# A change to a kernel

A Trainium2 kernel in Tile. Each change is traced through the code before it is run; then its result is given, and at the end why.

## The inputs

From the reference program:

~~~python
kernel_name = 'mk_adj_resnorm_d2_adj_256_4a4ca0'
~~~

The reference program's inputs, by name, type and shape:

~~~text
x: float32 [64, 256, 256]
adj: float32 [64, 256, 256]
L0_gnn_W: float32 [256, 256]
L0_gnn_b: float32 [256]
L0_gnn_alpha: float32 [1]
L1_gnn_w_se: float32 [3, 256]
L1_gnn_b_se: float32 [3]
L1_gnn_conv1_w: float32 [256, 256, 1]
L1_gnn_bn1_g: float32 [256]
L1_gnn_bn1_b: float32 [256]
L1_gnn_bn1_m: float32 [256]
L1_gnn_bn1_v: float32 [256]
L1_gnn_conv2_w: float32 [256, 256, 17]
L1_gnn_bn2_g: float32 [256]
L1_gnn_bn2_b: float32 [256]
L1_gnn_bn2_m: float32 [256]
L1_gnn_bn2_v: float32 [256]
L1_gnn_w_msg: float32 [256, 256]
L1_gnn_b_msg: float32 [256]
L1_gnn_w_ih: float32 [768, 512]
L1_gnn_b_ih: float32 [768]
L1_gnn_w_hh: float32 [768, 256]
L1_gnn_b_hh: float32 [768]
~~~

## The kernel

This version passes the check below.

~~~python
import math
from contextlib import ExitStack
import concourse.bass as bass
import concourse.tile as tile
from concourse import mybir
from concourse.masks import make_identity
from concourse._compat import with_exitstack
F32 = mybir.dt.float32
AF = mybir.ActivationFunctionType
ALU = mybir.AluOpType
AX = mybir.AxisListType
P = 128
LN_EPS = 1e-5
BN_EPS = 1e-5
MIN_ALPHA = 1e-10
def bcast_rows(v, n, rows=P):
    return bass.AP(tensor=v.tensor, offset=v.offset, ap=[[0, rows], [1, n]])
@with_exitstack
def kernel_body(
    ctx: ExitStack,
    tc: tile.TileContext,
    x: bass.AP,
    adj: bass.AP,
    w0T: bass.AP,
    b0: bass.AP,
    alpha: bass.AP,
    w_seT: bass.AP,
    b_se: bass.AP,
    conv1T: bass.AP,
    bn1_g: bass.AP,
    bn1_b: bass.AP,
    bn1_m: bass.AP,
    bn1_v: bass.AP,
    conv2T: bass.AP,
    bn2_g: bass.AP,
    bn2_b: bass.AP,
    bn2_m: bass.AP,
    bn2_v: bass.AP,
    w_msgT: bass.AP,
    b_msg: bass.AP,
    w_ihT: bass.AP,
    b_ih: bass.AP,
    w_hhT: bass.AP,
    b_hh: bass.AP,
    out: bass.AP,
):
    nc = tc.nc
    B, N, D = x.shape
    TAPS = conv2T.shape[1]
    PAD = TAPS // 2
    NSE = w_seT.shape[1]
    NCH = N // P
    DCH = D // P
    FL, NT = 48, 32
    GT = N // NT
    Q = P // GT
    NQ = B // Q
    assert N == 256 and D == 256 and B % Q == 0 and TAPS == FL - NT + 1 and FL == 3 * NT // 2
    const = ctx.enter_context(tc.tile_pool(name="const", bufs=1))
    dram = ctx.enter_context(tc.tile_pool(name="dram", bufs=1, space=bass.MemoryType.DRAM))
    ps = ctx.enter_context(tc.tile_pool(name="ps", bufs=4, space=bass.MemoryType.PSUM))
    psacc = ctx.enter_context(tc.tile_pool(name="psacc", bufs=4, space=bass.MemoryType.PSUM))
    loads = ctx.enter_context(tc.tile_pool(name="loads", bufs=2))
    work = ctx.enter_context(tc.tile_pool(name="work", bufs=2))
    freq = ctx.enter_context(tc.tile_pool(name="freq", bufs=1))
    small = ctx.enter_context(tc.tile_pool(name="small", bufs=4))
    def bank(name):
        return ps.tile([P, 512], F32, tag="bank", name=name)
    def accbank(name):
        return psacc.tile([P, 512], F32, tag="acc", name=name)
    xin, ain = {}, {}
    def load(g):
        if g >= B:
            return
        ain[g] = loads.tile([P, NCH, N], F32, name="adj_t")
        nc.sync.dma_start(ain[g], adj[g].rearrange("(c p) m -> p c m", p=P))
        xin[g] = loads.tile([P, NCH, D], F32, name="x_t")
        nc.sync.dma_start(xin[g], x[g].rearrange("(c p) f -> p c f", p=P))
    w0 = const.tile([P, DCH, D], F32)
    b0_t = const.tile([P, D], F32)
    wc1 = const.tile([P, DCH, D + NSE], F32)
    bc1 = const.tile([P, D + NSE], F32)
    wmsg = const.tile([P, DCH, D], F32)
    bmsg_t = const.tile([P, D], F32)
    alpha_t = const.tile([P, 1], F32)
    load(0)
    nc.sync.dma_start(alpha_t, bcast_rows(alpha, 1))
    load(1)
    nc.scalar.dma_start(w0, w0T.rearrange("(k p) o -> p k o", p=P))
    nc.scalar.dma_start(b0_t, bcast_rows(b0, D))
    nc.scalar.dma_start(wc1[:, :, :D], conv1T.rearrange("(k p) o -> p k o", p=P))
    nc.scalar.dma_start(wc1[:, :, D:], w_seT.rearrange("(k p) o -> p k o", p=P))
    nc.scalar.dma_start(wmsg, w_msgT.rearrange("(k p) o -> p k o", p=P))
    ident = const.tile([P, P], F32)
    make_identity(nc, ident)
    neg_half = const.tile([P, 4], F32)
    nc.vector.memset(neg_half, -0.5)
    nc.vector.tensor_scalar(alpha_t, alpha_t, MIN_ALPHA, None, op0=ALU.max)
    scols = const.tile([P, NCH, P], F32, name="scols")
    nc.gpsimd.memset(scols, 0.0)
    for c in (NSE, 32 + NSE):
        nc.gpsimd.memset(scols[:, :, c : c + 1], 1.0)
    HALF = 3 * DCH // 2
    wrz = const.tile([P, 7, HALF, D], F32)
    B11, B21, B22, T1, T2, T3, T4 = range(7)
    wn = const.tile([P, 3 * DCH, D], F32)
    brz_t = const.tile([P, 2, D], F32)
    bn_t = const.tile([P, 2, D], F32)
    bn2_bias = const.tile([P, DCH], F32)
    def batch_norms(pool):
        vectors = pool.tile([16, P], F32, name="bn_in")
        for i, a in enumerate((bn1_g, bn2_g, bn1_b, bn2_b, bn1_m, bn2_m, bn1_v, bn2_v)):
            nc.sync.dma_start(vectors[2 * i : 2 * i + 2], a.rearrange("(c p) -> c p", p=P))
        scale = pool.tile([P, D], F32, name="scale")
        yield
        p = bank("p_bn")
        nc.tensor.transpose(p[:, :16], vectors, ident[:16, :16])
        cols = pool.tile([P, 4, 4], F32, name="bn")
        nc.vector.tensor_copy(cols.rearrange("p i n -> p (i n)"), p[:, :16])
        g, b, m, v = (cols[:, i, :] for i in range(4))
        nc.vector.tensor_scalar(v, v, BN_EPS, None, op0=ALU.add)
        nc.gpsimd.tensor_tensor(v, v, neg_half, op=ALU.pow)
        nc.vector.tensor_mul(g, g, v)
        nc.vector.tensor_mul(m, m, g)
        nc.vector.tensor_sub(b, b, m)
        nc.vector.tensor_copy(bn2_bias, b[:, 2:4])
        ones = pool.tile([P, P], F32, name="ones")
        nc.vector.memset(ones, 1.0)
        rows = [bank("p_norm") for _ in range(2)]
        for i, col in enumerate((g[:, 0:1], g[:, 1:2], b[:, 0:1], b[:, 1:2], g[:, 2:3], g[:, 3:4])):
            diagonal = pool.tile([P, P], F32, name="diagonal", bufs=2)
            nc.vector.tensor_scalar(diagonal, ident, col, None, op0=ALU.mult)
            nc.tensor.matmul(rows[i // 4][:, i % 4 * P : (i % 4 + 1) * P], ones, diagonal, start=True, stop=True)
        nc.scalar.activation(scale, rows[1][:, :D], AF.Copy, scale=2.0 / FL)
        nc.vector.tensor_mul(
            wc1[:, :, :D], wc1[:, :, :D], rows[0][:, :D].unsqueeze(1).to_broadcast([P, DCH, D])
        )
        nc.vector.tensor_copy(bc1[:, :D], rows[0][:, D:])
        yield scale
    FREQ = tuple(3 * k for k in (-4, 2, -6, 1, 5, -7, -3)) + tuple(3 * k + 1 for k in (*range(8), *range(-8, 0)))
    NF = len(FREQ)
    RE = (1, 4, 6, 8, 9, 10, 11) + tuple(range(16, 32))
    IM = (3, 5, 7, 12, 13, 14, 15) + tuple(range(32, 48))
    NU = NF + 1
    GC = 5
    GW = 52
    NPARTS = 13
    KT = GC * TAPS
    TR = 16
    fm_rows = 2 * P + NT
    fm0 = P - PAD
    fm = dram.tile([fm_rows, FL], F32, name="fm")
    ud = [dram.tile([NU * GC, GW, D], F32, name=f"ud{i}") for i in range(3)]
    fwd = const.tile([P, GT // 2 + 2, FL], F32)
    DFT_W = {}
    def tables(pool):
        period = pool.tile([1, 25 * FL], F32, name="period")
        for k in range(FL):
            nc.vector.memset(period[:, k::FL], math.cos(2 * math.pi * k / FL))
        def wave(f, sine, n):
            first = 0 if not sine else (3 * FL // 4 if f > 0 else FL // 4)
            return period[:, first : first + abs(f) * (n - 1) + 1 : abs(f)]
        fwd_row = pool.tile([1, FL, FL], F32, name="fwd_row")
        w_row = pool.tile([1, TAPS, 2, NU], F32, name="w_row")
        zeros = pool.tile([NT, FL * fm_rows // NT], F32, name="zeros")
        nc.gpsimd.memset(zeros, 0.0)
        nc.gpsimd.dma_start(fm.rearrange("(p r) f -> p (r f)", p=NT), zeros)
        for r in range(2):
            nc.vector.memset(w_row[:, :, r, NF], (0.5, 1.0)[r])
        nc.vector.memset(w_row[:, 1::2, 1, NF], 0.0)
        for n, f in enumerate(FREQ):
            nc.vector.tensor_copy(w_row[:, :, 0, n], wave(f, False, TAPS))
            nc.vector.tensor_copy(w_row[:, :, 1, n], wave(f, True, TAPS))
        wd = dram.tile([TAPS, 2 * NU], F32, name="wd")
        nc.sync.dma_start(wd.unsqueeze(0), w_row.rearrange("p t h n -> p t (h n)"))
        wt = pool.tile([KT, 2 * NU], F32, name="wt")
        for c in range(GC):
            nc.sync.dma_start(wt[c * TR : (c + 1) * TR], wd[:TR])
        nc.sync.dma_start(wt[GC * TR :], bcast_rows(wd[TR], 2 * NU, GC))
        mask = pool.tile([KT, GC], F32, name="mask")
        dft_w = DFT_W[0] = pool.tile([KT, 2, NU, GC], F32, name="dft_w")
        nc.vector.tensor_reduce(
            mask, ident[:KT, : GC * TR].rearrange("p (c t) -> p c t", c=GC), AX.X, ALU.add
        )
        nc.vector.tensor_add(mask, mask, ident[:KT, GC * TR : KT])
        nc.vector.tensor_mul(
            dft_w.rearrange("p h n c -> p (h n) c"), wt.unsqueeze(2).to_broadcast([KT, 2 * NU, GC]),
            mask.unsqueeze(1).to_broadcast([KT, 2 * NU, GC]),
        )
        for r in range(2):
            nc.vector.memset(fwd_row[:, :, 2 * r], 1.0)
        nc.vector.memset(fwd_row[:, 1::2, 2], -1.0)
        for n, f in enumerate(FREQ):
            nc.vector.tensor_copy(fwd_row[:, :, RE[n]], wave(f, False, FL))
            nc.vector.tensor_copy(fwd_row[:, :, IM[n]], wave(-f, True, FL))
        nc.sync.dma_start(fm[fm0 : fm0 + FL].unsqueeze(0), fwd_row)
        for j in range(GT // 2 + 2):
            first = fm0 + PAD - NT * (j - 1)
            nc.sync.dma_start(fwd[:, j, :], fm[first : first + P])
    TAPS_OF = {}
    def load_taps(pool, n):
        if n == NPARTS:
            return
        ng = GW // NPARTS
        tp = TAPS_OF[n] = pool.tile([KT, ng, D], F32, name="taps", bufs=2)
        def taps(c, t, count, step):
            channel = min(c * GW + n * ng, D - ng)
            return bass.AP(
                tensor=conv2T.tensor, offset=conv2T.offset + (channel * TAPS + t) * D,
                ap=[[step * D, count], [TAPS * D, ng], [1, D]],
            )
        for c in range(GC):
            nc.sync.dma_start(tp[c * TR : (c + 1) * TR], taps(c, 0, TR, 1))
        nc.sync.dma_start(tp[GC * TR : KT - 1], taps(0, TR, GC - 1, GW * TAPS))
        nc.sync.dma_start(tp[KT - 1 :], taps(GC - 1, TR, 1, 1))
    def weights(pool, n, scale):
        ng = GW // NPARTS
        load_taps(pool, n + 1)
        tp = TAPS_OF.pop(n)
        nc.vector.tensor_mul(tp, tp, scale[:KT].unsqueeze(1).to_broadcast([KT, ng, D]))
        m = NU * GC
        us = [pool.tile([m, ng, D], F32, name=f"u_set{i}", bufs=2) for i in range(4)]
        for i in range(2):
            for j in range(0, ng, 2):
                p = accbank("p_u").rearrange("p (g o) -> p g o", g=2)
                for h in range(2):
                    nc.tensor.matmul(
                        p[:m, h], DFT_W[0][:, i].rearrange("p n c -> p (n c)"), tp[:, j + h], start=True, stop=True
                    )
                nc.scalar.copy(us[i][:, j : j + 2], p[:m])
            if i == 1:
                nc.vector.tensor_sub(us[3], us[1], us[0])
                nc.gpsimd.tensor_tensor(us[2], us[0], us[1], op=ALU.add)
                for d, u in zip(ud, (us[0], us[3], us[2])):
                    nc.gpsimd.dma_start(d[:, n * ng : (n + 1) * ng], u)
            yield
    def layernorm(y, engine, eps=LN_EPS):
        chunks = range(y.shape[1])
        st = small.tile([P, NCH, nc.vector.BN_STATS_DIM], F32, name="ln_st")
        mv = small.tile([P, NCH, nc.vector.BN_AGGR_DIM], F32, name="ln_mv")
        rs = small.tile([P, NCH], F32, name="ln_rs")
        for c in chunks:
            nc.vector.bn_stats(st[:, c, :], y[:, c, :])
            nc.vector.bn_aggr(mv[:, c, :], st[:, c, :])
        nc.vector.tensor_scalar(rs[:, : len(chunks)], mv[:, : len(chunks), 1], eps, None, op0=ALU.add)
        nc.gpsimd.tensor_tensor(rs[:, : len(chunks)], rs[:, : len(chunks)], neg_half[:, : len(chunks)], op=ALU.pow)
        if engine is nc.vector:
            for c in chunks:
                nc.vector.tensor_scalar(
                    y[:, c, :], y[:, c, :], mv[:, c, 0:1], rs[:, c : c + 1], op0=ALU.subtract, op1=ALU.mult
                )
        else:
            mr = small.tile([P, NCH], F32, name="ln_mr")
            nc.vector.scalar_tensor_tensor(mr[:, : len(chunks)], mv[:, : len(chunks), 0], -1.0, rs[:, : len(chunks)], op0=ALU.mult, op1=ALU.mult)
            for c in chunks:
                nc.scalar.activation(
                    y[:, c, :], y[:, c, :], AF.Identity, bias=mr[:, c : c + 1], scale=rs[:, c : c + 1]
                )
    xc_d = [dram.tile([Q, N, D], F32, name=f"xc_d{q}") for q in range(NQ)]
    x1_d = [dram.tile([Q, N, D], F32, name=f"x1_d{q}") for q in range(NQ)]
    xn_d = [dram.tile([P, 2 * DCH, N], F32, name=f"xn_d{g}") for g in range(B)]
    ADJT, DIS, XB, X1, XN, MSG, AT = {}, {}, {}, {}, {}, {}, {}
    def layer0(g):
        a_t, x_t = ain.pop(g), xin.pop(g)
        adjT = work.tile([P, NCH, 3, P], F32, name="adjT", bufs=3)
        ADJT[g] = adjT
        deg = small.tile([P, NCH], F32, name="deg")
        if g < 2:
            nc.vector.tensor_reduce(deg, a_t, AX.X, ALU.add)
        else:
            for c in range(NCH):
                nc.scalar.activation(adjT[:, c, 0:2, :].rearrange("p n q -> p (n q)"), a_t[:, c, :], AF.Copy, accum_out=deg[:, c : c + 1])
        nc.vector.scalar_tensor_tensor(deg, deg, 0.0, deg, op0=ALU.is_equal, op1=ALU.add)
        dis = small.tile([P, NCH], F32, name="dis")
        nc.gpsimd.tensor_tensor(dis, deg, neg_half[:, :NCH], op=ALU.pow)
        adeg = small.tile([P, NCH], F32, name="adeg")
        nc.vector.tensor_scalar(adeg, deg, alpha_t, None, op0=ALU.mult)
        p = bank("p_adjT").rearrange("p (c n) -> p c n", c=NCH)
        for mc in range(NCH):
            for c in range(NCH):
                nc.tensor.transpose(p[:, mc, c * P : (c + 1) * P], a_t[:, c, mc * P : (mc + 1) * P], ident)
        nc.scalar.copy(adjT[:, :, 0:3:2, :], p.rearrange("p c (n q) -> p c n q", q=P))
        for mc in range(NCH):
            nc.vector.scalar_tensor_tensor(
                adjT[:, mc, 1, :], ident, adeg[:, mc : mc + 1], adjT[:, mc, 2 * mc, :],
                op0=ALU.mult, op1=ALU.add,
            )
        x1 = work.tile([P, NCH, D], F32, name="x1")
        X1[g] = x1
        for c in range(NCH):
            nc.scalar.activation(x1[:, c, :], x_t[:, c, :], AF.Copy, scale=dis[:, c : c + 1])
        nc.gpsimd.tensor_tensor(x_t, x_t, b0_t.unsqueeze(1).to_broadcast([P, NCH, D]), op=ALU.add)
        yield
        hT = work.tile([P, DCH, N], F32, name="hT", bufs=1)
        p = bank("p_hT").rearrange("p (k n) -> p k n", k=DCH)
        for k in range(DCH):
            for mc in range(NCH):
                nc.tensor.matmul(
                    p[:, k, :], x1[:, mc, k * P : (k + 1) * P],
                    adjT[:, mc, 1 - mc : 3 - mc, :].rearrange("p n q -> p (n q)"),
                    start=mc == 0, stop=mc == NCH - 1,
                )
        nc.scalar.copy(hT, p)
        yield
        p = bank("p_out0").rearrange("p (c o) -> p c o", c=NCH)
        for c in range(NCH):
            for k in range(DCH):
                nc.tensor.matmul(
                    p[:, c, :], hT[:, k, c * P : (c + 1) * P], w0[:, k, :], start=k == 0, stop=k == DCH - 1
                )
        for c in range(NCH):
            nc.vector.scalar_tensor_tensor(
                x1[:, c, :], p[:, c, :], dis[:, c : c + 1], x_t[:, c, :], op0=ALU.mult, op1=ALU.add
            )
        layernorm(x1, nc.scalar)
        nc.scalar.dma_start(x1_d[g // Q][g % Q].rearrange("(c p) d -> p c d", p=P), x1)
        yield
    def layer1(g, V, place):
        x1, adjT = X1.pop(g), ADJT.pop(g)
        xn = work.tile([P, 2 * DCH, N], F32, name="xn")
        x1T = xn[:, :DCH]
        p = bank("p_x1T").rearrange("p (k n) -> p k n", k=DCH)
        for k in range(DCH):
            for c in range(NCH):
                nc.tensor.transpose(p[:, k, c * P : (c + 1) * P], x1[:, c, k * P : (k + 1) * P], ident)
        nc.scalar.copy(x1T, p)
        yield
        h = work.tile([P, NCH, D + NSE], F32, name="h", bufs=1)
        for c in range(NCH):
            p = bank("p_conv1")[:, : D + NSE]
            for k in range(DCH):
                nc.tensor.matmul(
                    p, x1T[:, k, c * P : (c + 1) * P], wc1[:, k, :], start=k == 0, stop=k == DCH - 1
                )
            nc.vector.tensor_tensor(h[:, c, :], p, bc1, op=ALU.add)
        nc.scalar.activation(h[:, :, :D], h[:, :, :D], AF.Relu)
        s3 = h[:, :, D:]
        cols = scols.rearrange("p c (q r) -> p c q r", r=32)
        nc.vector.tensor_copy(cols[:, :, :, :NSE], s3.unsqueeze(2).to_broadcast([P, NCH, 4, NSE]))
        sq3 = small.tile([P, NCH, NSE], F32, name="sq3")
        nc.vector.scalar_tensor_tensor(sq3, s3, -1.0, s3, op0=ALU.mult, op1=ALU.mult)
        nsq = small.tile([P, NCH], F32, name="nsq")
        nc.vector.tensor_reduce(nsq, sq3, AX.X, ALU.add)
        nc.vector.tensor_scalar(
            cols[:, :, 2:4, NSE], nsq.unsqueeze(2).to_broadcast([P, NCH, 2]), 0.5, None, op0=ALU.mult
        )
        yield
        msg = work.tile([P, NCH, D], F32, name="msg", bufs=1)
        p = bank("p_msg").rearrange("p (c d) -> p c d", c=NCH)
        for c in range(NCH):
            for k in range(DCH):
                nc.tensor.matmul(
                    p[:, c, :], x1T[:, k, c * P : (c + 1) * P], wmsg[:, k, :], start=k == 0, stop=k == DCH - 1
                )
        nc.vector.tensor_tensor(msg, p, bmsg_t.unsqueeze(1).to_broadcast([P, NCH, D]), op=ALU.add)
        nc.scalar.activation(msg, msg, AF.Relu)
        yield
        mid = GT // 2
        for k in range(DCH):
            p = bank("p_dft")
            for c, t0, t1 in ((0, 0, mid + 1), (1, mid - 1, GT)):
                first = t0 + 1 - c * mid
                nc.tensor.matmul(
                    p[:, t0 * FL : t1 * FL], h[:, c, k * P : (k + 1) * P],
                    fwd[:, first : first + t1 - t0, :].rearrange("p t f -> p (t f)"),
                    start=c == 0, stop=True, skip_group_check=c == 1,
                )
            nc.scalar.copy(
                V[:, :, k, place * GT : (place + 1) * GT],
                p[:, : GT * FL].rearrange("p (t f) -> p f t", f=FL),
            )
        yield
        p = bank("p_rows")
        for c in range(NCH):
            nc.tensor.transpose(p[:, c * P : (c + 1) * P], scols[:, c, :], ident)
        dl = work.tile([64, N], F32, name="dist_l", bufs=1)
        nc.scalar.copy(dl, p[0:64, :N])
        dr = work.tile([64, N], F32, name="dist_r", bufs=1)
        nc.vector.tensor_copy(dr, p[64:P, :N])
        yield
        aT = work.tile([P, NCH, 2, P], F32, name="aT", bufs=1)
        for c in range(NCH):
            rows = slice(32 * c, 32 * c + 32)
            p = bank("p_dist")[:, :N]
            nc.tensor.matmul(p, dl[rows, c * P : (c + 1) * P], dr[rows, :], start=True, stop=True)
            nc.scalar.activation(aT[:, c].rearrange("p n q -> p (n q)"), p, AF.Exp, bias=nsq[:, c : c + 1], scale=2.0)
        nc.vector.tensor_mul(aT, aT, adjT[:, :, 0:3:2, :])
        yield
        p = bank("p_nmp").rearrange("p (k n) -> p k n", k=DCH)
        for k in range(DCH):
            for mc in range(NCH):
                nc.tensor.matmul(
                    p[:, k, :], msg[:, mc, k * P : (k + 1) * P], aT[:, mc].rearrange("p n q -> p (n q)"),
                    start=mc == 0, stop=mc == NCH - 1,
                )
        nc.scalar.copy(xn[:, DCH:], p)
        nc.scalar.dma_start(xn_d[g], xn)
        yield
    VM = freq.tile([P, FL, D], F32, name="VM")
    V, M = VM.rearrange("p f (k q) -> p f k q", k=DCH), VM
    def load_u(n, i):
        u = ustream.tile([P, DCH, D], F32, name="u")
        nc.sync.dma_start(
            u, ud[i][n * GC : (n + 1) * GC].rearrange("c g o -> (c g) o")[:D].rearrange("(k p) o -> p k o", p=P)
        )
        return u
    def product(p, j, v, u):
        for k in range(DCH):
            nc.tensor.matmul(p[:, j * D : (j + 1) * D], v[:, k, :], u[:, k, :], start=k == 0, stop=k == DCH - 1)
    def half(p):
        return p.rearrange("p (j o) -> p j o", j=2)
    PAIRS = [(0,), (1, 2), (3, 4), (5, 6)] + [(7 + i, 15 + i) for i in (0, 4, 1, 5, 2, 6, 3, 7)]
    STEPS = len(PAIRS)
    AB = {}
    def of_pair(T, at, step):
        first, last = at[PAIRS[step][0]], at[PAIRS[step][-1]]
        return T[:, first : last + 1 : max(last - first, 1)]
    def sums(step):
        AB[step] = freq.tile([P, 2, DCH, P], F32, name="ab", bufs=2)
        nc.vector.tensor_add(AB[step][:, : len(PAIRS[step])], of_pair(V, RE, step), of_pair(V, IM, step))
    def products(step):
        ab = AB.pop(step)
        if step + 1 < STEPS:
            sums(step + 1)
        if step == 0:
            p = accbank("p_real")
            for r in range(2):
                product(p, r, V[:, 2 * r], load_u(NF, r))
            nc.scalar.copy(M[:, 0:3:2, :], half(p))
            sub2(M[:, 0, :], M[:, 2, :])
            yield
        count = len(PAIRS[step])
        re, im = of_pair(M, RE, step), of_pair(M, IM, step)
        p = {}
        for t, v in ((1, of_pair(V, RE, step)), (0, ab), (2, of_pair(V, IM, step))):
            q = accbank(f"p_k{t}")
            for j, n in enumerate(PAIRS[step]):
                product(q, j, v[:, j], load_u(n, t))
            p[t] = half(q)[:, :count]
            if t == 0:
                nc.scalar.copy(re, p[0])
            elif t == 2:
                nc.vector.tensor_add(im, re, p[1])
                nc.vector.tensor_sub(re, re, p[2])
            yield
    def sub2(lo, hi):
        nc.vector.tensor_sub(hi, lo, hi)
        nc.vector.scalar_tensor_tensor(lo, lo, 2.0, hi, op0=ALU.mult, op1=ALU.subtract)
    def add2(lo, hi):
        nc.vector.tensor_add(hi, lo, hi)
        nc.vector.scalar_tensor_tensor(lo, lo, 2.0, hi, op0=ALU.mult, op1=ALU.subtract)
    def blocks(first, by, count=1):
        return bass.AP(
            tensor=M.tensor, offset=M.offset + first * D, ap=[list(M.ap[0]), [by * D, 2], [1, count * D]]
        )
    def four(re, im):
        by = im - re
        sub2(blocks(re, by, 2), blocks(re + 2, by, 2))
        sub2(blocks(re, by), blocks(re + 1, by))
        add2(M[:, re + 2, :], M[:, im + 3, :])
        sub2(M[:, im + 2, :], M[:, re + 3, :])
    stt = nc.vector.scalar_tensor_tensor
    def real_part(t, x, y, angle):
        c, s = math.cos(angle), math.sin(angle)
        if abs(c) >= abs(s):
            stt(t, y, -s / c, x, op0=ALU.mult, op1=ALU.add)
            return c
        stt(t, x, c / s, y, op0=ALU.mult, op1=ALU.subtract)
        return s
    def imaginary_part(t, x, y, angle):
        c, s = math.cos(angle), math.sin(angle)
        if abs(c) >= abs(s):
            stt(t, x, s / c, y, op0=ALU.mult, op1=ALU.add)
            return c
        stt(t, y, c / s, x, op0=ALU.mult, op1=ALU.add)
        return s
    def turned(re, im, angle):
        t = freq.tile([P, 2, D], F32, name="turn", bufs=3)
        x, y = M[:, re, :], M[:, im, :]
        real_part(t[:, int(re > im), :], x, y, angle)
        return imaginary_part(t[:, int(re < im), :], x, y, angle), t
    ORDER = (0, 2, 1, 3, 4, 6, 5, 7)
    def real_transform():
        sub2(M[:, 0:3:2, :], M[:, 1:4:2, :])
        yield
        sub2(M[:, 4:6, :].rearrange("p a o -> p (a o)"), M[:, 6:8, :].rearrange("p a o -> p (a o)"))
        add2(M[:, 6, :], M[:, 7, :])
        r = math.sqrt(0.5)
        for i, by in enumerate((-1.0, 1.0, -r, r)):
            stt(M[:, 4 + i, :], M[:, 4 + i, :], by, M[:, i, :], op0=ALU.mult, op1=ALU.add)
        stt(M[:, 0:4, :], M[:, 0:4, :], 2.0, M[:, 4:8, :], op0=ALU.mult, op1=ALU.subtract)
        yield
        four(8, 12)
        yield
        nc.vector.tensor_sub(M[:, 8, :], M[:, 0, :], M[:, 8, :])
        nc.vector.tensor_add(M[:, 12, :], M[:, 4, :], M[:, 12, :])
        for i, x, y in ((1, 9, 13), (2, 10, 14), (3, 15, 11)):
            angle = math.pi * ORDER[i] / 8
            t = freq.tile([P, 2, D], F32, name="turn", bufs=3)
            by = real_part(t[:, 0, :], M[:, x, :], M[:, y, :], angle)
            imaginary_part(t[:, 1, :], M[:, x, :], M[:, y, :], angle)
            stt(M[:, 8 + i, :], t[:, 0, :], -by, M[:, i, :], op0=ALU.mult, op1=ALU.add)
            stt(M[:, 12 + i, :], t[:, 1, :], by, M[:, 4 + i, :], op0=ALU.mult, op1=ALU.add)
            yield
        stt(M[:, 0:8, :], M[:, 0:8, :], 2.0, M[:, 8:16, :], op0=ALU.mult, op1=ALU.subtract)
        yield
    CR, CI = 16, 32
    def complex_begin(step):
        i = PAIRS[step][0] - 7
        sub2(blocks(CR + i, 16), blocks(CR + i + 8, 16))
        yield
        if i >= 4:
            i -= 4
            sub2(blocks(CR + i, 16), blocks(CR + i + 4, 16))
            yield
            add2(M[:, CR + 8 + i, :], M[:, CI + 12 + i, :])
            sub2(M[:, CI + 8 + i, :], M[:, CR + 12 + i, :])
            yield
    def four_turned(re, im, angle):
        by, low = abs(re - im), min(re, im)
        z = [blocks(low + i, by) for i in range(4)]
        c2, t2 = turned(re + 2, im + 2, 2 * angle)
        stt(z[2], t2, -c2, z[0], op0=ALU.mult, op1=ALU.add)
        stt(z[0], t2, c2, z[0], op0=ALU.mult, op1=ALU.add)
        yield
        c1, t1 = turned(re + 1, im + 1, angle)
        c3, t3 = turned(re + 3, im + 3, 3 * angle)
        stt(z[3], t3, -c3 / c1, t1, op0=ALU.mult, op1=ALU.add)
        stt(t1, t3, c3 / c1, t1, op0=ALU.mult, op1=ALU.add)
        stt(z[1], t1, -c1, z[0], op0=ALU.mult, op1=ALU.add)
        stt(z[0], t1, c1, z[0], op0=ALU.mult, op1=ALU.add)
        yield
        for lo, hi, by in ((re + 2, im + 3, c1), (im + 2, re + 3, -c1)):
            stt(M[:, hi, :], M[:, hi, :], by, M[:, lo, :], op0=ALU.mult, op1=ALU.add)
            stt(M[:, lo, :], M[:, lo, :], 2.0, M[:, hi, :], op0=ALU.mult, op1=ALU.subtract)
        yield
    def output(q, n, re, im):
        plain = M[:, n // 8 * 8 + ORDER.index(n % 8), :]
        x, y = M[:, re, :], M[:, im, :]
        t = freq.tile([P, 2, D], F32, name="turn", bufs=3)
        by = [real_part(t[:, j, :], x, y, 2 * math.pi * (n + 16 * j) / FL) for j in range(2)]
        low = min(re, im)
        for j in range(2):
            stt(M[:, low + 16 * j, :], t[:, j, :], by[j], plain, op0=ALU.mult, op1=ALU.add)
        nc.sync.dma_start(
            xc_d[q].rearrange("g (t a b) d -> (g t) a b d", a=2, b=16)[:, :, n, :], M[:, low : low + 17 : 16, :]
        )
    def complex_end(q):
        four(CR, CI)
        yield
        for outs in (((0, 0, 0), (8, 1, 0)), ((4, 2, 0), (12, 3, 1))):
            for n, i, exchanged in outs:
                output(q, n, (CR, CI)[exchanged] + i, (CI, CR)[exchanged] + i)
            yield
        add2(M[:, CR + 4 : CR + 6, :], M[:, CI + 6 : CI + 8, :])
        sub2(M[:, CI + 4 : CI + 6, :], M[:, CR + 6 : CR + 8, :])
        yield
        for n, re, im, angle in ((2, CR + 4, CI + 4, math.pi / 4), (6, CI + 6, CR + 6, 3 * math.pi / 4)):
            low = min(re, im)
            c, t = turned(re + 1, im + 1, angle)
            stt(blocks(low + 1, 16), t, -c, blocks(low, 16), op0=ALU.mult, op1=ALU.add)
            stt(blocks(low, 16), t, c, blocks(low, 16), op0=ALU.mult, op1=ALU.add)
            yield
            output(q, n, re, im)
            output(q, n + 8, re + 1, im + 1)
            yield
        for n, re, im, angle in ((1, CR + 8, CI + 8, math.pi / 8), (3, CI + 12, CR + 12, 3 * math.pi / 8)):
            yield from four_turned(re, im, angle)
            output(q, n, re, im)
            output(q, n + 8, re + 1, im + 1)
            yield
            output(q, n + 4, re + 2, im + 2)
            output(q, n + 12, im + 3, re + 3)
            yield
    GATE, CONV, SUMS = {}, {}, {}
    def load_conv(g):
        CONV[g] = gate.tile([P, NCH, D], F32, name="xc_g")
        nc.sync.dma_start(CONV[g], xc_d[g // Q][g % Q].rearrange("(c p) d -> p c d", p=P))
    def load_gate(g):
        x1 = gate.tile([P, NCH, D], F32, name="x1_g")
        nc.sync.dma_start(x1, x1_d[g // Q][g % Q].rearrange("(c p) d -> p c d", p=P))
        inputs = gate.tile([P, 3 * DCH, N], F32, name="inputs")
        nc.sync.dma_start(inputs[:, : 2 * DCH], xn_d[g])
        GATE[g] = x1, inputs
    def residual(g):
        nc.gpsimd.dma_start(
            CONV[g], x1_d[g // Q][g % Q].rearrange("(c p) d -> p c d", p=P), accum_op=ALU.add
        )
    def transposed(g):
        xc = CONV.pop(g)
        xcT = GATE[g][1][:, 2 * DCH :]
        p = bank("p_xcT").rearrange("p (k n) -> p k n", k=DCH)
        for k in range(DCH):
            for c in range(NCH):
                nc.tensor.transpose(p[:, k, c * P : (c + 1) * P], xc[:, c, k * P : (k + 1) * P], ident)
        for k in range(DCH):
            nc.scalar.activation(xcT[:, k], p[:, k], AF.Relu, bias=bn2_bias[:, k : k + 1])
    def halves(inputs):
        return [inputs[:, i * HALF : (i + 1) * HALF, c * P : (c + 1) * P] for c in range(2) for i in range(2)]
    def input_sums(g):
        A11, A12, A21, A22 = halves(GATE[g][1])
        S = SUMS[g] = gate.tile([P, 4, HALF, P], F32, name="sums", bufs=1)
        nc.gpsimd.tensor_tensor(S[:, 2], A11, A21, op=ALU.subtract)
        nc.gpsimd.tensor_tensor(S[:, 0], A21, A22, op=ALU.add)
        nc.gpsimd.tensor_tensor(S[:, 1], S[:, 0], A11, op=ALU.subtract)
        nc.gpsimd.tensor_tensor(S[:, 3], A12, S[:, 1], op=ALU.subtract)
    def gru(g):
        following = g % Q + 1 < Q
        (x1, inputs), S = GATE.pop(g), SUMS.pop(g)
        trz = gate.tile([P, 4, D], F32, name="trz", bufs=1)
        nn = gate.tile([P, NCH, D], F32, name="nn", bufs=1)
        if following:
            load_gate(g + 1)
        A11, A12, A21, A22 = halves(inputs)
        def block(p, j, a, b):
            for k in range(HALF):
                nc.tensor.matmul(
                    p[:, j * D : (j + 1) * D], a[:, k], wrz[:, b, k], start=k == 0, stop=k == HALF - 1
                )
        p15, p26 = accbank("p_rz"), accbank("p_rz")
        block(p15, 0, A11, B11)
        block(p26, 0, A12, B21)
        block(p15, 1, S[:, 0], T1)
        block(p26, 1, S[:, 1], T2)
        yield
        if following:
            residual(g + 1)
        first = gate.tile([P, 2, D], F32, name="first", tag="gn")
        nc.vector.tensor_add(first, half(p15), brz_t)
        nc.vector.tensor_add(trz[:, 0:2], first[:, 0:1].to_broadcast([P, 2, D]), half(p26))
        p7, p34 = accbank("p_rz"), accbank("p_rz")
        block(p7, 0, S[:, 2], T3)
        block(p34, 0, S[:, 3], B22)
        block(p34, 1, A22, T4)
        nc.vector.tensor_add(trz[:, 3], trz[:, 1], p7[:, :D])
        nc.vector.tensor_add(trz[:, 1:3], trz[:, 1:4:2], half(p34))
        nc.scalar.activation(trz[:, 0:4:2], trz[:, 0:4:2], AF.Tanh, scale=0.5)
        nc.vector.tensor_add(trz[:, 1:4:2], trz[:, 1:4:2], first[:, 1:2].to_broadcast([P, 2, D]))
        nc.scalar.activation(trz[:, 1:4:2], trz[:, 1:4:2], AF.Tanh, scale=0.5)
        if following:
            transposed(g + 1)
        yield
        for c in range(NCH):
            terms = [(inputs[:, k, c * P : (c + 1) * P], wn[:, k]) for k in range(3 * DCH)]
            if c == 0 and following:
                input_sums(g + 1)
            if c == 1 and g % Q + 2 < Q:
                load_conv(g + 2)
            p = accbank("p_n")
            for o, part in ((1, terms[:DCH]), (0, terms[DCH:])):
                for j, (lhsT, w) in enumerate(part):
                    nc.tensor.matmul(
                        p[:, o * D : (o + 1) * D], lhsT, w, start=j == 0, stop=j == len(part) - 1
                    )
            gn = gate.tile([P, 2, D], F32, name="gn")
            nc.vector.tensor_add(gn, p.rearrange("p (i d) -> p i d", i=2), bn_t)
            nc.vector.scalar_tensor_tensor(
                gn[:, 1, :], trz[:, 2 * c], 1.0, gn[:, 1, :], op0=ALU.add, op1=ALU.mult
            )
            nc.vector.scalar_tensor_tensor(
                gn[:, 0, :], gn[:, 1, :], 0.5, gn[:, 0, :], op0=ALU.mult, op1=ALU.add
            )
            nc.scalar.activation(nn[:, c, :], gn[:, 0, :], AF.Tanh)
            if g == B - 1:
                part = slice(c, c + 1)
            elif c == NCH - 1:
                part = slice(0, NCH)
            else:
                yield
                continue
            y, t, n = x1[:, part], trz[:, 1:4:2][:, part], nn[:, part]
            nc.vector.scalar_tensor_tensor(y, t, 3.0, y, op0=ALU.add, op1=ALU.mult)
            nc.vector.scalar_tensor_tensor(n, t, 1.0, n, op0=ALU.subtract, op1=ALU.mult)
            nc.vector.tensor_sub(y, y, n)
            layernorm(y, nc.scalar, 4 * LN_EPS)
            nc.scalar.dma_start(out[g].rearrange("(c p) d -> p c d", p=P)[:, part], y)
            yield
    def merge(main, other, every=1):
        for i, _ in enumerate(main):
            yield
            if i % every == every - 1 and next(other, "end") != "end":
                yield
        yield from other
    def chain(*stages):
        for stage in stages:
            yield from stage
    def take(stage, n):
        for _ in range(n):
            if next(stage, "end") == "end":
                return
            yield
    def both(a, b):
        while [s for s in (a, b) if next(s, "end") != "end"]:
            yield
    def run(stage):
        for _ in stage:
            pass
    PLACES = (("other",), ("layer0",), (), (), ("layer0",), ("other", "layer0"), ())
    def graphs(first, part, V, others):
        for i in part:
            load(first + i + 3)
            given = {"layer0": layer0(first + i + 2) if i + 2 < Q else iter(()), "other": others[i]}
            for piece, _ in enumerate(layer1(first + i, V, i)):
                yield
                for name in PLACES[piece]:
                    if next(given[name], "end") != "end":
                        yield
            yield from given["other"]
    with tc.tile_pool(name="setup", bufs=1) as setup:
        norms = batch_norms(setup)
        next(norms)
        load_taps(setup, 0)
        nc.sync.dma_start(bmsg_t, bcast_rows(b_msg, D))
        nc.sync.dma_start(bc1[:, D:], bcast_rows(b_se, NSE))
        run(merge(layer0(0), layer0(1)))
        scale2 = next(norms)
        tables(setup)
        load(2)
        def gate_weights():
            for b, half_inputs, cols in ((B11, 0, 0), (T1, 0, 1), (B21, 1, 0), (B22, 1, 1)):
                at = slice(cols * D, (cols + 1) * D)
                if half_inputs == 0:
                    parts = ((slice(0, DCH), w_hhT), (slice(DCH, HALF), w_ihT[D : D + P]))
                else:
                    parts = ((slice(0, 1), w_ihT[D + P :]), (slice(1, HALF), w_ihT[:D]))
                for k, w in parts:
                    nc.sync.dma_start(wrz[:, b, k], w[:, at].rearrange("(k p) o -> p k o", p=P))
            for k, w in ((0, w_hhT), (DCH, w_ihT[D:]), (2 * DCH, w_ihT[:D])):
                nc.sync.dma_start(wn[:, k : k + DCH], w[:, 2 * D :].rearrange("(k p) o -> p k o", p=P))
            yield
            yield
            for to, a, b in ((T3, B22, T1), (T1, T1, B11), (T2, B22, T1), (T4, B21, T2)):
                nc.vector.tensor_sub(wrz[:, to], wrz[:, a], wrz[:, b])
            yield
        more_weights = gate_weights()
        others = [weights(setup, i, scale2) for i in range(NPARTS)]
        others += [take(more_weights, 1) for i in range(NPARTS, Q)]
        run(graphs(0, range(Q), V, others))
        bih_t = setup.tile([P, 3 * D], F32, name="bih", tag="taps", bufs=2)
        nc.sync.dma_start(bih_t, bcast_rows(b_ih, 3 * D))
        bhh_t = setup.tile([P, 3 * D], F32, name="bhh", tag="taps", bufs=2)
        nc.sync.dma_start(bhh_t, bcast_rows(b_hh, 3 * D))
        brz = brz_t.rearrange("p i d -> p (i d)")
        nc.vector.tensor_add(brz, bih_t[:, : 2 * D], bhh_t[:, : 2 * D])
        nc.vector.tensor_sub(brz_t[:, 1], brz_t[:, 1], brz_t[:, 0])
        nc.vector.tensor_copy(bn_t[:, 0, :], bih_t[:, 2 * D :])
        nc.vector.tensor_copy(bn_t[:, 1, :], bhh_t[:, 2 * D :])
    ustream = ctx.enter_context(tc.tile_pool(name="ustream", bufs=6))
    gate = ctx.enter_context(tc.tile_pool(name="gate", bufs=2))
    ahead = ctx.enter_context(tc.tile_pool(name="ahead", bufs=1))
    AHEAD = 6
    V2 = ahead.tile([P, FL, DCH, AHEAD * GT], F32, name="V2")
    EARLY = 4
    def gates(q, part):
        for i in part:
            if i == 0:
                load_conv(q * Q)
                load_gate(q * Q)
                yield
                load_conv(q * Q + 1)
                residual(q * Q)
                yield
                transposed(q * Q)
                yield
                input_sums(q * Q)
                yield
            yield from gru(q * Q + i)
    def nothing():
        return iter(())
    late = nothing()
    for q in range(NQ):
        first = (q + 1) * Q
        more = q + 1 < NQ
        end = complex_end(q)
        if more:
            if q:
                others = [both(take(late, 3 if i % 3 == 0 else 2), take(end, 2)) for i in range(AHEAD)]
            else:
                others = [nothing() for _ in range(AHEAD)]
            begin = chain(merge(layer0(first), layer0(first + 1)), graphs(first, range(AHEAD), V2, others))
        sums(0)
        real = real_transform()
        for step in range(STEPS):
            if step < 4:
                run(products(step))
            else:
                run(merge(products(step), take(real, 1)))
                run(complex_begin(step))
            if q:
                run(take(late, (0, 1, 1, 1, 1, 1, 2, 1, 2, 1, 2, 1)[step]))
            else:
                run(take(begin, 2 + step // 4))
        run(real)
        if not q:
            run(merge(begin, end, 3))
        elif more:
            run(merge(merge(take(late, 20), take(begin, 6), 3), take(end, 5), 5))
            run(begin)
        else:
            run(merge(late, end, 2))
        if more:
            run(late)
            run(end)
            for f in range(0, FL, 12):
                nc.scalar.copy(V[:, f : f + 12, :, : AHEAD * GT], V2[:, f : f + 12])
            early = gates(q, range(EARLY))
            others = [take(early, 2) for _ in range(Q)]
            run(graphs(first, range(AHEAD, Q), V, others))
            run(early)
            late = gates(q, range(EARLY, Q))
        else:
            run(gates(q, range(Q)))
_OUT = ((64, 256, 256), "float32")
def kernel(**inputs):
    import numpy as _np
    import concourse.bacc as _bacc
    import concourse.tile as _tile
    from concourse import mybir as _mybir
    from concourse.bass_utils import run_bass_kernel_spmd as _run
    i = {k: _np.asarray(v) for k, v in inputs.items()}
    given = {
        "x": i["x"],
        "adj": i["adj"],
        "w0T": i["L0_gnn_W"].T,
        "b0": i["L0_gnn_b"],
        "alpha": i["L0_gnn_alpha"],
        "w_seT": i["L1_gnn_w_se"].T,
        "b_se": i["L1_gnn_b_se"],
        "conv1T": i["L1_gnn_conv1_w"][:, :, 0].T,
        "bn1_g": i["L1_gnn_bn1_g"],
        "bn1_b": i["L1_gnn_bn1_b"],
        "bn1_m": i["L1_gnn_bn1_m"],
        "bn1_v": i["L1_gnn_bn1_v"],
        "conv2T": i["L1_gnn_conv2_w"].transpose(1, 2, 0),
        "bn2_g": i["L1_gnn_bn2_g"],
        "bn2_b": i["L1_gnn_bn2_b"],
        "bn2_m": i["L1_gnn_bn2_m"],
        "bn2_v": i["L1_gnn_bn2_v"],
        "w_msgT": i["L1_gnn_w_msg"].T,
        "b_msg": i["L1_gnn_b_msg"],
        "w_ihT": i["L1_gnn_w_ih"].T,
        "b_ih": i["L1_gnn_b_ih"],
        "w_hhT": i["L1_gnn_w_hh"].T,
        "b_hh": i["L1_gnn_b_hh"],
    }
    nc = _bacc.Bacc("TRN2", target_bir_lowering=False, num_devices=1)
    arrays, args = {}, []
    for name, a in given.items():
        a = _np.ascontiguousarray(a)
        arrays[f"in_{name}_dram"] = a
        args.append(nc.dram_tensor(f"in_{name}_dram", a.shape, _mybir.dt.from_np(a.dtype), kind="ExternalInput").ap())
    shape, dtype = _OUT
    args.append(nc.dram_tensor("out_dram", shape, _mybir.dt.from_np(_np.dtype(dtype)), kind="ExternalOutput").ap())
    with _tile.TileContext(nc) as tc:
        kernel_body(tc, *args)
    r = _run(nc, [arrays], core_ids=[0])
    return r.results[0]["out_dram"]
~~~

## The check

Each version is built for the chip and then run in the instruction-level simulator with its race detector on. The run must end, and the outputs must be finite and agree with the reference within bounds. A version can fail by a data race, a semaphore race, a deadlock, NaN or inf, wrong values, a read of memory that it has not written, or a refusal by the build. The simulator fills memory that was never written with NaN and refuses most reads of bytes that still belong to an earlier tile. Tile gives a tile its slot at its first write; tiles of one tag take their slots in the order in which the code first writes them, while other ready work may be reordered; a deadlock over slots is found when the kernel is built.

## Change 1, to the kernel above

~~~diff
--- before.py
+++ after.py
@@ -68,6 +68,9 @@
         return ps.tile([P, 512], F32, tag="bank", name=name)
     def accbank(name):
         return psacc.tile([P, 512], F32, tag="acc", name=name)
+    marks = []
+    def mark(op):
+        marks.append(op.ins)
     xin, ain = {}, {}
     def load(g):
         if g >= B:
@@ -309,8 +312,10 @@
                     p[:, c, :], hT[:, k, c * P : (c + 1) * P], w0[:, k, :], start=k == 0, stop=k == DCH - 1
                 )
         for c in range(NCH):
-            nc.vector.scalar_tensor_tensor(
-                x1[:, c, :], p[:, c, :], dis[:, c : c + 1], x_t[:, c, :], op0=ALU.mult, op1=ALU.add
+            mark(
+                nc.vector.scalar_tensor_tensor(
+                    x1[:, c, :], p[:, c, :], dis[:, c : c + 1], x_t[:, c, :], op0=ALU.mult, op1=ALU.add
+                )
             )
         layernorm(x1, nc.scalar)
         nc.scalar.dma_start(x1_d[g // Q][g % Q].rearrange("(c p) d -> p c d", p=P), x1)
@@ -332,7 +337,7 @@
                 nc.tensor.matmul(
                     p, x1T[:, k, c * P : (c + 1) * P], wc1[:, k, :], start=k == 0, stop=k == DCH - 1
                 )
-            nc.vector.tensor_tensor(h[:, c, :], p, bc1, op=ALU.add)
+            mark(nc.vector.tensor_tensor(h[:, c, :], p, bc1, op=ALU.add))
         nc.scalar.activation(h[:, :, :D], h[:, :, :D], AF.Relu)
         s3 = h[:, :, D:]
         cols = scols.rearrange("p c (q r) -> p c q r", r=32)
@@ -352,7 +357,7 @@
                 nc.tensor.matmul(
                     p[:, c, :], x1T[:, k, c * P : (c + 1) * P], wmsg[:, k, :], start=k == 0, stop=k == DCH - 1
                 )
-        nc.vector.tensor_tensor(msg, p, bmsg_t.unsqueeze(1).to_broadcast([P, NCH, D]), op=ALU.add)
+        mark(nc.vector.tensor_tensor(msg, p, bmsg_t.unsqueeze(1).to_broadcast([P, NCH, D]), op=ALU.add))
         nc.scalar.activation(msg, msg, AF.Relu)
         yield
         mid = GT // 2
@@ -384,7 +389,7 @@
             p = bank("p_dist")[:, :N]
             nc.tensor.matmul(p, dl[rows, c * P : (c + 1) * P], dr[rows, :], start=True, stop=True)
             nc.scalar.activation(aT[:, c].rearrange("p n q -> p (n q)"), p, AF.Exp, bias=nsq[:, c : c + 1], scale=2.0)
-        nc.vector.tensor_mul(aT, aT, adjT[:, :, 0:3:2, :])
+        mark(nc.vector.tensor_mul(aT, aT, adjT[:, :, 0:3:2, :]))
         yield
         p = bank("p_nmp").rearrange("p (k n) -> p k n", k=DCH)
         for k in range(DCH):
@@ -456,8 +461,11 @@
     def four(re, im):
         by = im - re
         sub2(blocks(re, by, 2), blocks(re + 2, by, 2))
+        yield
         sub2(blocks(re, by), blocks(re + 1, by))
+        yield
         add2(M[:, re + 2, :], M[:, im + 3, :])
+        yield
         sub2(M[:, im + 2, :], M[:, re + 3, :])
     stt = nc.vector.scalar_tensor_tensor
     def real_part(t, x, y, angle):
@@ -490,7 +498,7 @@
             stt(M[:, 4 + i, :], M[:, 4 + i, :], by, M[:, i, :], op0=ALU.mult, op1=ALU.add)
         stt(M[:, 0:4, :], M[:, 0:4, :], 2.0, M[:, 4:8, :], op0=ALU.mult, op1=ALU.subtract)
         yield
-        four(8, 12)
+        run(four(8, 12))
         yield
         nc.vector.tensor_sub(M[:, 8, :], M[:, 0, :], M[:, 8, :])
         nc.vector.tensor_add(M[:, 12, :], M[:, 4, :], M[:, 12, :])
@@ -520,58 +528,61 @@
         by, low = abs(re - im), min(re, im)
         z = [blocks(low + i, by) for i in range(4)]
         c2, t2 = turned(re + 2, im + 2, 2 * angle)
+        yield
         stt(z[2], t2, -c2, z[0], op0=ALU.mult, op1=ALU.add)
         stt(z[0], t2, c2, z[0], op0=ALU.mult, op1=ALU.add)
         yield
         c1, t1 = turned(re + 1, im + 1, angle)
+        yield
         c3, t3 = turned(re + 3, im + 3, 3 * angle)
+        yield
         stt(z[3], t3, -c3 / c1, t1, op0=ALU.mult, op1=ALU.add)
         stt(t1, t3, c3 / c1, t1, op0=ALU.mult, op1=ALU.add)
+        yield
         stt(z[1], t1, -c1, z[0], op0=ALU.mult, op1=ALU.add)
         stt(z[0], t1, c1, z[0], op0=ALU.mult, op1=ALU.add)
         yield
         for lo, hi, by in ((re + 2, im + 3, c1), (im + 2, re + 3, -c1)):
             stt(M[:, hi, :], M[:, hi, :], by, M[:, lo, :], op0=ALU.mult, op1=ALU.add)
             stt(M[:, lo, :], M[:, lo, :], 2.0, M[:, hi, :], op0=ALU.mult, op1=ALU.subtract)
-        yield
+            yield
     def output(q, n, re, im):
         plain = M[:, n // 8 * 8 + ORDER.index(n % 8), :]
         x, y = M[:, re, :], M[:, im, :]
         t = freq.tile([P, 2, D], F32, name="turn", bufs=3)
         by = [real_part(t[:, j, :], x, y, 2 * math.pi * (n + 16 * j) / FL) for j in range(2)]
+        yield
         low = min(re, im)
         for j in range(2):
             stt(M[:, low + 16 * j, :], t[:, j, :], by[j], plain, op0=ALU.mult, op1=ALU.add)
         nc.sync.dma_start(
             xc_d[q].rearrange("g (t a b) d -> (g t) a b d", a=2, b=16)[:, :, n, :], M[:, low : low + 17 : 16, :]
         )
+        yield
     def complex_end(q):
-        four(CR, CI)
-        yield
-        for outs in (((0, 0, 0), (8, 1, 0)), ((4, 2, 0), (12, 3, 1))):
-            for n, i, exchanged in outs:
-                output(q, n, (CR, CI)[exchanged] + i, (CI, CR)[exchanged] + i)
-            yield
+        yield from four(CR, CI)
+        yield
+        for n, i, exchanged in ((0, 0, 0), (8, 1, 0), (4, 2, 0), (12, 3, 1)):
+            yield from output(q, n, (CR, CI)[exchanged] + i, (CI, CR)[exchanged] + i)
         add2(M[:, CR + 4 : CR + 6, :], M[:, CI + 6 : CI + 8, :])
+        yield
         sub2(M[:, CI + 4 : CI + 6, :], M[:, CR + 6 : CR + 8, :])
         yield
         for n, re, im, angle in ((2, CR + 4, CI + 4, math.pi / 4), (6, CI + 6, CR + 6, 3 * math.pi / 4)):
             low = min(re, im)
             c, t = turned(re + 1, im + 1, angle)
+            yield
             stt(blocks(low + 1, 16), t, -c, blocks(low, 16), op0=ALU.mult, op1=ALU.add)
             stt(blocks(low, 16), t, c, blocks(low, 16), op0=ALU.mult, op1=ALU.add)
             yield
-            output(q, n, re, im)
-            output(q, n + 8, re + 1, im + 1)
-            yield
+            yield from output(q, n, re, im)
+            yield from output(q, n + 8, re + 1, im + 1)
         for n, re, im, angle in ((1, CR + 8, CI + 8, math.pi / 8), (3, CI + 12, CR + 12, 3 * math.pi / 8)):
             yield from four_turned(re, im, angle)
-            output(q, n, re, im)
-            output(q, n + 8, re + 1, im + 1)
-            yield
-            output(q, n + 4, re + 2, im + 2)
-            output(q, n + 12, im + 3, re + 3)
-            yield
+            yield from output(q, n, re, im)
+            yield from output(q, n + 8, re + 1, im + 1)
+            yield from output(q, n + 4, re + 2, im + 2)
+            yield from output(q, n + 12, im + 3, re + 3)
     GATE, CONV, SUMS = {}, {}, {}
     def load_conv(g):
         CONV[g] = gate.tile([P, NCH, D], F32, name="xc_g")
@@ -626,14 +637,14 @@
         if following:
             residual(g + 1)
         first = gate.tile([P, 2, D], F32, name="first", tag="gn")
-        nc.vector.tensor_add(first, half(p15), brz_t)
+        mark(nc.vector.tensor_add(first, half(p15), brz_t))
         nc.vector.tensor_add(trz[:, 0:2], first[:, 0:1].to_broadcast([P, 2, D]), half(p26))
         p7, p34 = accbank("p_rz"), accbank("p_rz")
         block(p7, 0, S[:, 2], T3)
         block(p34, 0, S[:, 3], B22)
         block(p34, 1, A22, T4)
         nc.vector.tensor_add(trz[:, 3], trz[:, 1], p7[:, :D])
-        nc.vector.tensor_add(trz[:, 1:3], trz[:, 1:4:2], half(p34))
+        mark(nc.vector.tensor_add(trz[:, 1:3], trz[:, 1:4:2], half(p34)))
         nc.scalar.activation(trz[:, 0:4:2], trz[:, 0:4:2], AF.Tanh, scale=0.5)
         nc.vector.tensor_add(trz[:, 1:4:2], trz[:, 1:4:2], first[:, 1:2].to_broadcast([P, 2, D]))
         nc.scalar.activation(trz[:, 1:4:2], trz[:, 1:4:2], AF.Tanh, scale=0.5)
@@ -653,7 +664,7 @@
                         p[:, o * D : (o + 1) * D], lhsT, w, start=j == 0, stop=j == len(part) - 1
                     )
             gn = gate.tile([P, 2, D], F32, name="gn")
-            nc.vector.tensor_add(gn, p.rearrange("p (i d) -> p i d", i=2), bn_t)
+            mark(nc.vector.tensor_add(gn, p.rearrange("p (i d) -> p i d", i=2), bn_t))
             nc.vector.scalar_tensor_tensor(
                 gn[:, 1, :], trz[:, 2 * c], 1.0, gn[:, 1, :], op0=ALU.add, op1=ALU.mult
             )
@@ -669,7 +680,7 @@
                 yield
                 continue
             y, t, n = x1[:, part], trz[:, 1:4:2][:, part], nn[:, part]
-            nc.vector.scalar_tensor_tensor(y, t, 3.0, y, op0=ALU.add, op1=ALU.mult)
+            mark(nc.vector.scalar_tensor_tensor(y, t, 3.0, y, op0=ALU.add, op1=ALU.mult))
             nc.vector.scalar_tensor_tensor(n, t, 1.0, n, op0=ALU.subtract, op1=ALU.mult)
             nc.vector.tensor_sub(y, y, n)
             layernorm(y, nc.scalar, 4 * LN_EPS)
@@ -695,6 +706,14 @@
     def run(stage):
         for _ in stage:
             pass
+    def paced(main, other, every=1):
+        marks.clear()
+        for _ in main:
+            for i in marks[every - 1 :: every]:
+                with tc.issue_after(i):
+                    next(other, "end")
+            del marks[: len(marks) // every * every]
+            yield
     PLACES = (("other",), ("layer0",), (), (), ("layer0",), ("other", "layer0"), ())
     def graphs(first, part, V, others):
         for i in part:
@@ -774,7 +793,7 @@
         end = complex_end(q)
         if more:
             if q:
-                others = [both(take(late, 3 if i % 3 == 0 else 2), take(end, 2)) for i in range(AHEAD)]
+                others = [take(late, 3 if i % 3 == 0 else 2) for i in range(AHEAD)]
             else:
                 others = [nothing() for _ in range(AHEAD)]
             begin = chain(merge(layer0(first), layer0(first + 1)), graphs(first, range(AHEAD), V2, others))
@@ -792,12 +811,11 @@
                 run(take(begin, 2 + step // 4))
         run(real)
         if not q:
-            run(merge(begin, end, 3))
+            run(paced(begin, end))
         elif more:
-            run(merge(merge(take(late, 20), take(begin, 6), 3), take(end, 5), 5))
-            run(begin)
+            run(paced(chain(merge(take(late, 20), take(begin, 6), 3), begin), end))
         else:
-            run(merge(late, end, 2))
+            run(paced(late, end))
         if more:
             run(late)
             run(end)
~~~

### Trace

1. The diff, in order.
   - `marks`/`mark(op)`: a Python list holding `op.ins`.
   - `layer0`, `layer1`, `gru`: some vector instructions are wrapped in `mark(...)`. Operands are unchanged.
   - `four`: three yields, so it becomes a generator. `real_transform` uses `run(four(8, 12))`.
   - `four_turned`: more yields. `output` becomes a generator with two yields. `complex_end` is re-cut with `yield from`. These touch `M`, tag `turn` (3 slots) and `xc_d[q]`.
   - `paced(main, other, every=1)`: new. It advances `other` once per mark, inside `tc.issue_after(i)`.
   - Main loop: `others` for q > 0 no longer takes from `end`. Three `merge(...)` calls that carried `end` become `paced(...)`.

2. Is any generator called and dropped? `four` has two callers, `run(four(8, 12))` and `yield from four(CR, CI)`. Every `output(...)` call in `complex_end` is under `yield from`. `run` is defined later in the same function, before the first iteration of `real_transform`, so the name resolves. No work is lost this way.

3. Does `complex_end` keep its instruction order? In the first group, the pairs (0, 8) and (4, 12) become the sequence 0, 8, 4, 12. The `turned` / `stt` / `output` sequence is otherwise the same, so each read of `M` sees the same earlier writes within this generator.
   The stages interleaved with it write `V2` (from `layer1(first + i, V2, i)`) or `gate` tiles, never `M`. The copies into `V`, which aliases `M`, come after `run(end)`. This closes.

4. Tag `turn`, 3 slots: in `four_turned`, t2 is last read by `stt(z[0], t2, c2, ...)`, before t1 and t3 are first written. Only t1 and t3 live on together. `output` has one. `real_transform` is finished by `run(real)` before `end` starts. At most two are live, so three slots suffice.

5. Can `issue_after` close a cycle? The edge goes from a `complex_end` vector instruction to a marked vector instruction already traced, so it points backwards in program order. Slot waits on `turn` depend only on earlier `complex_end` accesses. No line shown produces a forward edge. The loop in `paced` iterates over a slice copy, and `complex_end` calls no `mark`, so the list is stable. Whether the returned object carries `.ins` is not in the printed lines.

6. Does `paced` finish `other`? The old `merge` ends with `yield from other`, which drains the second generator. `paced` has no such line: its last lines are `del marks[...]` and `yield`. So `end` gets exactly as many `next` calls as there are marks. Any remainder must be run elsewhere.
   Afterwards the code has `if more: run(late); run(end)`. The other branch is `else: run(gates(q, range(Q)))`, with no `run(end)`. With B = 64, GT = 8, Q = 16 and NQ = 4, `more` is false for q = 3. Passes q = 0, 1, 2 are drained; q = 3 depends on the count.

7. Steps needed by `complex_end`, counted in yields.
   - `yield from four` 3, then 1: 4.
   - Four outputs of 2: 12.
   - After `add2` and after `sub2`: 14.
   - Two trips of (1 after `turned`, 1 after the two `stt`, 2 + 2 for outputs) = 6 each: 26.
   - Two trips of `four_turned` plus four outputs. `four_turned` yields after t2, after z[0], after t1, after t3, after the t1 update, after z[1]/z[0], and twice in its loop: 8. Outputs add 8, so 16 per trip: 42, then 58.
   
   The last DMA is issued before yield 58, in the 58th `next`; its last `stt` pair is in that same call.

8. Marks available at q = 3. Here `late` is `gates(2, range(4, 16))`, made at the end of q = 2: 12 calls of `gru`. None is graph 63, so each `gru` has 4 yields: after the first blocks, after `transposed`, after c = 0, and after c = 1.
   Marks per segment: 0; 2 (`first` and `trz[:, 1:3]`); 1 (`gn`); 2 (`gn` and `y`). That is 5 per `gru`.
   
   Before `paced`, the twelve product steps take 0+1+1+1+1+1+2+1+2+1+2+1 = 14 yields. These are three whole `gru` calls (12) and two segments of the fourth. `marks.clear()` then discards the marks so far.
   Left: segments 3 and 4 of the fourth, 1 + 2 = 3 marks, and eight whole calls, 8 × 5 = 40. The total is 43.

9. 43 is less than 58. Call 42 completes the trip for (1, CR + 8, CI + 8), whose outputs are n = 1, 9, 5, 13. Call 43 only runs the first `turned` of the trip for (3, CI + 12, CR + 12). Its outputs n = 3, 11, 7, 15 are never traced. Each `output` stores rows `[:, :, n, :]` of `g (t a b) d` with b = 16, a = 2, so it fills time rows n and n + 16 of each 32-row tile. Since n runs over 0..15, rows with n in {3, 7, 11, 15} of `xc_d[3]` have no writer.

10. Who reads them? `run(gates(3, range(16)))` starts with `load_conv(48)`: `nc.sync.dma_start(CONV[g], xc_d[g // Q][g % Q]...)` with 48 // 16 = 3. It reads all 256 rows. `xc_d3` is its own DRAM tile with bufs=1, so the missing bytes hold no older result; they were never written, and the simulator fills such memory with NaN.
    `residual(48)` adds x1 onto them and keeps NaN. `transposed` passes them through TensorE, which the Trainium skill's TensorE page describes as a matmul with the identity. A contraction over partitions spreads a NaN row across the other nodes. `xcT`, the gates and `out[48..63]` become non-finite.

11. Remaining places: at q = 0, `paced(begin, end)` may also leave some of `end`, but `run(end)` follows before `gates(0, ...)`. The same holds for q = 1 and 2. Dropping `take(end, 2)` from `others` there loses nothing.

12. Weighing: the only fault found is certain on every schedule. `paced` lacks the drain that `merge` had, and q = 3 has 43 marks for 58 steps. The cause is a read of unwritten DRAM rows in `xc_d[3]`. The expected report is NaN appearing on the way to graphs 48 to 63. A report naming the unwritten read itself is the next most likely form.

Verdict before the run: it produces NaN or inf (chance of passing: 4 in 100).

### Result

The version produced NaN or inf.

~~~text
NonfiniteError: xc_d3_124 has 16384 nan elements, 25%
~~~

## Trying a fix

Step 9 found it: four of sixteen `output` calls missing is the message's 25%, and 64 of `xc_d3`'s 256 rows per graph times 256 columns is 16384. `paced` must drain `other`, as `merge` does; an extra `run(end)` in the last branch would mend only that caller.

~~~diff
--- before.py
+++ after.py
@@ -715,4 +715,5 @@
             del marks[: len(marks) // every * every]
             yield
+        yield from other
     PLACES = (("other",), ("layer0",), (), (), ("layer0",), ("other", "layer0"), ())
     def graphs(first, part, V, others):
~~~

The fifteen calls still owed after 43 marks now run before `gates(3, range(16))`, so every row of `xc_d[3]` has a writer. The drained part carries no `issue_after` edge and allocates only `turn` tiles, as before. In the earlier passes `end` may finish before the rest of `late`, which shares no tile with it. A second fault, hidden behind the NaN in the last pass, remains possible but none is visible. Chance of passing: 93 in 100.

The patched version passed the check.

The patch cures the fault: the passing run confirms that `paced` now drains `end`. It does not show how the drained steps are scheduled, and the patched version was not run on a chip. The drained calls carry no `issue_after` edge, so at q = 3 the last 15 steps give up the pacing that the change set out to add. The later `run(end)` under `if more:` now finds nothing left.

## Why change 1 failed

A Python generator emits instructions only as far as it is advanced; Tile cannot order or wait for a store that was never traced. The rule comes from the code: `merge` ends with `yield from other`, which drained `end` before the change. The stores would be missing from the program on a chip as well, which would then read DRAM rows this run never wrote (not run).

The trace in hindsight. Steps 6 to 9 decided it: no drain in `paced`, 58 steps against 43 marks, and the four phases left out. The recount agrees at every total. Two asides are too narrow. Step 5 says that slot waits on `turn` depend only on earlier `complex_end` accesses, yet `real_transform` writes tiles of the same tag, so the first `turn` tiles of `complex_end` can wait on those; `run(real)` traces them earlier, so no forward edge follows. Step 3's list of what the interleaved stages write leaves out, among others, the `work` and `small` tiles of `layer0` and `layer1`; none of these is `M`.

The message settles the doubt in step 12: it reports NaN. It does not show how far the NaN goes, so the spread to graphs 48 to 63 in step 10 stays unconfirmed. Step 5 left `.ins` to unseen lines; the patched version, with `mark` and `issue_after` unchanged, builds and passes.

To carry over. When a helper that interleaves two generators is replaced, check whether the new one drains the second. If it does not, see that each branch drains it later, or count its steps against the advances there, above all on the last trip of the outer loop.
